# A change to a kernel

A Trainium2 kernel in raw Bass. Each change is traced through the code before it is run; then its result is given, and at the end why.

## The inputs

From the reference program:

~~~python
kernel_name = 'mk_dlrm_tower_d1_rec_r8_48d76f'
~~~

The reference program's inputs, by name, type and shape:

~~~text
dense_ctx: float32 [1024, 16]
ids: int32 [1024, 40]
tbl_0: float32 [1250, 64]
tbl_1: float32 [1250, 64]
tbl_2: float32 [1250, 64]
tbl_3: float32 [1000, 64]
tbl_4: float32 [125000, 64]
tbl_5: float32 [125000, 64]
tbl_6: float32 [1250, 64]
tbl_7: float32 [125000, 64]
tbl_8: float32 [1250, 64]
tbl_9: float32 [12500, 64]
tbl_10: float32 [12500, 64]
tbl_11: float32 [1250, 64]
tbl_12: float32 [12500, 64]
tbl_13: float32 [1000, 64]
tbl_14: float32 [12500, 64]
tbl_15: float32 [12500, 64]
tbl_16: float32 [12500, 64]
tbl_17: float32 [1000, 64]
tbl_18: float32 [12500, 64]
tbl_19: float32 [1000, 64]
tbl_20: float32 [1250, 64]
tbl_21: float32 [1000, 64]
tbl_22: float32 [1250, 64]
tbl_23: float32 [1250, 64]
tbl_24: float32 [1250, 64]
tbl_25: float32 [1250, 64]
tbl_26: float32 [1250, 64]
tbl_27: float32 [1000, 64]
tbl_28: float32 [1250, 64]
tbl_29: float32 [1250, 64]
tbl_30: float32 [1000, 64]
tbl_31: float32 [1250, 64]
tbl_32: float32 [1250, 64]
tbl_33: float32 [1250, 64]
tbl_34: float32 [1000, 64]
tbl_35: float32 [1250, 64]
tbl_36: float32 [1250, 64]
tbl_37: float32 [1000, 64]
tbl_38: float32 [1000, 64]
tbl_39: float32 [1000, 64]
W_top1: float32 [796, 512]
b_top1: float32 [512]
W_top2: float32 [512, 256]
b_top2: float32 [256]
W_top3: float32 [256, 1]
L0_rec_kernel: float32 [64, 780, 64]
~~~

## The kernel

This version passes the check below.

~~~python
from contextlib import ExitStack
import numpy as np
import concourse.bass as bass
from concourse import mybir
P = 128
FIELDS, EMBED, BATCH = 40, 64, 1024
DENSE, HID1, HID2 = 16, 512, 256
BLOCKS = FIELDS // 2
HALF = 512
HALVES = BATCH // HALF
BTILES = BATCH // P
QUAD = 4
GROUP = 16 * QUAD
CHUNK = 4
STEP_COLS = 2 * P
TABLE_ROWS = [1250, 1250, 1250, 1000, 125000, 125000, 1250, 125000, 1250, 12500, 12500, 1250, 12500, 1000,
              12500, 12500, 12500, 1000, 12500, 1000, 1250, 1000, 1250, 1250, 1250, 1250, 1250, 1000, 1250,
              1250, 1000, 1250, 1250, 1250, 1000, 1250, 1250, 1000, 1000, 1000]
HOT_BLOCKS = 2
HOT_FIELDS = 2 * HOT_BLOCKS
HOT_TILES = -(-min(TABLE_ROWS) // P)
SMALL = [f for f in range(FIELDS) if TABLE_ROWS[f] <= HOT_TILES * P][:HOT_FIELDS]
ORDER = SMALL + [f for f in range(FIELDS) if f not in SMALL]
RAW_RING, X_RING, Y_RING = 4, 2, 8
R_RING, HL_RING = 2, 2
def pair_index(i, j):
    return i * (2 * FIELDS - i - 1) // 2 + (j - i - 1)
def plan():
    steps, tiles = [], []
    for n in range(BLOCKS):
        if n % 2:
            steps.append(("diag", n, n, len(tiles)))
            tiles.append([(2 * n - 2, 2 * n - 1), (2 * n, 2 * n + 1)])
        for m in range(n):
            steps.append(("full", n, m, len(tiles)))
            tiles.append([(2 * m, 2 * n), (2 * m + 1, 2 * n)])
            tiles.append([(2 * m, 2 * n + 1), (2 * m + 1, 2 * n + 1)])
    return steps, tiles
STEPS, TILES = plan()
NSTEPS, NTILES = len(STEPS), len(TILES)
CHUNKS = NSTEPS // CHUNK
QUADS = -(-NTILES // QUAD)
GROUPS = -(-NTILES // GROUP)
DENSE_ROW = P - DENSE
SEL = 32 - 2
assert NSTEPS % CHUNK == 0
def z_row(q):
    return q // GROUP, 32 * (q % QUAD) + 2 * ((q % GROUP) // QUAD)
def sum_place(i):
    return QUAD * (i // HALVES) + QUAD + 1 + 2 * (i % HALVES)
AHEAD = 4
LOW = 4
MID = 6
def turn_steps():
    first = [next((s for s, x in enumerate(STEPS) if x[1] == n), 0) for n in range(BLOCKS)]
    out = [0, 0]
    for n in range(2, BLOCKS):
        ahead = 0 if n <= LOW else 2 if n < MID else AHEAD
        out.append(first[n] - ahead)
    return out
TURN = turn_steps()
LO_LATER = 2
LOW_AT = [min(TURN[n] + LO_LATER, next((s for s, q in enumerate(STEPS) if q[1] == n), 0)) for n in range(BLOCKS)]
X_POOL = 8
K_POOL = 10
CALM = 36
PER_STEP = 2
def gather_plan():
    out = [[] for _ in range(NSTEPS)]
    units = [(n, t, f) for n in range(HOT_BLOCKS + RAW_RING, BLOCKS) for t in range(BTILES) for f in range(2)]
    for s in range(NSTEPS):
        while units and TURN[units[0][0] - RAW_RING] <= s and (s < CALM or len(out[s]) < PER_STEP):
            out[s].append(units.pop(0))
    assert not units
    for s, us in enumerate(out):
        assert all(s < TURN[n] or s < CALM for n, _, _ in us)
    return out
GATHERS = gather_plan()
def build(nc, dense_t, ids, hot_ids, hot_tables, tables, w1, b1, w2, b2, w3, kstream, consts, out):
    F32, F32R, I32 = mybir.dt.float32, mybir.dt.float32r, mybir.dt.int32
    ALU, ACT = mybir.AluOpType, mybir.ActivationFunctionType
    with ExitStack() as ctx:
        def sb(name, shape, dt=F32):
            return ctx.enter_context(nc.sbuf_tensor(name, shape, dt))
        def sem(name):
            return ctx.enter_context(nc.semaphore(name))
        cst = sb("cst", [P, P + SEL + 32 + HOT_TILES])
        ident = cst[:, 0:P]
        sel = cst[:, P:P + SEL + 32]
        hot_row = cst[:, P + SEL + 32:]
        idx = sb("idx", [P, BTILES, FIELDS], I32)
        raw = sb("raw", [P, RAW_RING, BTILES, P])
        emb = sb("emb", [P, BLOCKS, BATCH])
        diag_emb = sb("diag_emb", [P, BATCH])
        x = sb("x", [P, X_RING, 2, BATCH], F32R)
        low = sb("low", [P, BATCH], F32R)
        k_raw = sb("k_raw", [P, R_RING, CHUNK, STEP_COLS])
        k_hi = sb("k_hi", [P, HL_RING, CHUNK, STEP_COLS], F32R)
        k_lo = sb("k_lo", [P, HL_RING, CHUNK, STEP_COLS], F32R)
        y = sb("y", [P, Y_RING, BATCH])
        with ExitStack() as early:
            def hot(name, shape, dt=F32):
                return early.enter_context(nc.sbuf_tensor(name, shape, dt))
            hot_raw = hot("hot_raw", [P, 2, HOT_TILES, EMBED])
            hot_idx = hot("hot_idx", [P, 2, BATCH], I32)
            hot_w = hot("hot_w", [P, 2, HOT_TILES, 2 * EMBED], F32R)
            onehot = hot("onehot", [P, 2, BATCH], F32R)
        z = sb("z", [P, GROUPS, BATCH])
        w3_sb = sb("w3_sb", [P, HID2 // P])
        b1_sb = sb("b1_sb", [P, HID1 // P])
        b2_sb = sb("b2_sb", [P, HID2 // P])
        out_sb = y[0:1, 0, :]
        w1_sb = raw[:, :, :, :].rearrange("p r t c -> p (r t c)")[:, 0:GROUPS * HID1].rearrange(
            "p (g n) -> p g n", g=GROUPS)
        w2_sb = emb[:, BLOCKS - 1, :].rearrange("p (k n) -> p k n", n=HID2)
        h1 = emb[:, 0:HID1 // P, :]
        h2 = emb[:, HID1 // P:HID1 // P + HID2 // P, :]
        prod = [ctx.enter_context(nc.psum_tensor(f"prod{i}", [P, BATCH], F32)) for i in range(2)]
        zsum = ctx.enter_context(nc.psum_tensor("zsum", [P, BATCH], F32))
        turned = ctx.enter_context(nc.psum_tensor("turned", [P, BATCH], F32))
        idx_in = sem("idx_in")
        const_in = sem("const_in")
        small_in = sem("small_in")
        w1_in = sem("w1_in")
        w2_in = sem("w2_in")
        gathered = [sem(f"gathered{i}") for i in range(RAW_RING)]
        hot_in = [sem(f"hot_in{i}") for i in range(2)]
        hot_hi = sem("hot_hi")
        hot_lo = sem("hot_lo")
        onehot_ready = sem("onehot_ready")
        onehot_used = sem("onehot_used")
        looked = [turned, prod[0], prod[1]]
        hot_low_saved = sem("hot_low_saved")
        hot_summed = sem("hot_summed")
        k_in = [sem(f"k_in{i}") for i in range(R_RING)]
        khi_ready = sem("khi_ready")
        klo_ready = sem("klo_ready")
        block_turned = sem("block_turned")
        emb_ready = sem("emb_ready")
        block_saved = sem("block_saved")
        xhi_ready = sem("xhi_ready")
        high_ready = sem("high_ready")
        low_ready = sem("low_ready")
        xlo_ready = sem("xlo_ready")
        prod_ready = sem("prod_ready")
        y_ready = sem("y_ready")
        half_summed = sem("half_summed")
        z_saved = sem("z_saved")
        h_acc = sem("h_acc")
        h_ready = sem("h_ready")
        out_done = sem("out_done")
        def steps_tiles(s):
            return STEPS[s][3] if s < NSTEPS else NTILES
        def tiles_before_block(n):
            return next((STEPS[s][3] for s in range(NSTEPS) if STEPS[s][1] >= n), NTILES)
        block = ctx.enter_context(nc.Block())
        @block.sync
        def _(sp):
            sp.dma_start(idx[:, :, :], ids.rearrange("(t p) f -> p t f", p=P)).then_inc(idx_in, 16)
            def load_hot(f):
                if f >= 2:
                    sp.wait_ge(onehot_ready, HOT_TILES * (f - 1))
                sp.dma_start(hot_raw[:, f % 2, :, :], hot_tables[f]).then_inc(hot_in[f % 2], 16)
                sp.dma_start(hot_idx[:, f % 2, :], hot_ids[f, :].partition_broadcast(P)).then_inc(hot_in[f % 2], 16)
            load_hot(0)
            sp.dma_start(cst[:, :], consts).then_inc(const_in, 16)
            load_hot(1)
            for c in range(CHUNKS):
                if c == R_RING:
                    for f in range(2, HOT_FIELDS):
                        load_hot(f)
                if c >= R_RING:
                    sp.wait_ge(klo_ready, c - R_RING + 1)
                for h in range(2):
                    sp.dma_start(k_raw[64 * h:64 * h + 64, c % R_RING, :, :],
                                 kstream[:, c, :, :]).then_inc(k_in[c % R_RING], 16)
                if c == 2:
                    sp.dma_start(w3_sb[:, :], w3).then_inc(small_in, 16)
                    sp.dma_start(b1_sb[:, :], b1).then_inc(small_in, 16)
                    sp.dma_start(b2_sb[:, :], b2).then_inc(small_in, 16)
            sp.wait_ge(block_turned, BLOCKS - HOT_BLOCKS)
            sp.dma_start(w1_sb, w1).then_inc(w1_in, 16)
            sp.dma_start(z[DENSE_ROW:P, GROUPS - 1, :], dense_t).then_inc(small_in, 16)
            sp.wait_ge(xlo_ready, 2 * (BLOCKS - HOT_BLOCKS))
            sp.dma_start(w2_sb, w2).then_inc(w2_in, 16)
            sp.wait_ge(h_ready, 2 * (HID1 // P + HID2 // P) + HALVES)
            sp.dma_start(out, out_sb).then_inc(out_done, 16)
            sp.wait_ge(out_done, 16)
        def split_weights(eng, c):
            eng.wait_ge(khi_ready, c + 1)
            eng.tensor_tensor(k_lo[:, c % HL_RING, :, :], k_raw[:, c % R_RING, :, :],
                              k_hi[:, c % HL_RING, :, :].bitcast(F32), ALU.subtract).then_inc(klo_ready, 1)
        def split_block(eng, n):
            eng.wait_ge(emb_ready, n + 1 - HOT_BLOCKS)
            eng.wait_ge(high_ready, n + 1 - HOT_BLOCKS)
            eng.tensor_tensor(low[:, :], emb[:, n, :], low[:, :].bitcast(F32), ALU.subtract).then_inc(low_ready, 1)
        @block.gpsimd
        def _(pool):
            def gather(n, t, f):
                field = ORDER[2 * n + f]
                pool.indirect_dma_start(
                    raw[:, (n - HOT_BLOCKS) % RAW_RING, t, EMBED * f:EMBED * (f + 1)], None, tables[field],
                    bass.IndirectOffsetOnAxis(ap=idx[:, t, field:field + 1], axis=0),
                ).then_inc(gathered[(n - HOT_BLOCKS) % RAW_RING], 16)
            pool.wait_ge(idx_in, 16)
            for n in range(HOT_BLOCKS, HOT_BLOCKS + RAW_RING):
                for t in range(BTILES):
                    for f in range(2):
                        gather(n, t, f)
            for s in range(NSTEPS):
                c = s // CHUNK + 1
                if s % CHUNK == 2 and max(2, K_POOL) <= c < CHUNKS:
                    split_weights(pool, c)
                for nn in range(X_POOL, BLOCKS):
                    if TURN[nn] == s:
                        split_block(pool, nn)
                for n, t, f in GATHERS[s]:
                    if (t, f) == (0, 0):
                        pool.wait_ge(block_turned, n + 1 - HOT_BLOCKS - RAW_RING)
                    gather(n, t, f)
        @block.tensor
        def _(pe):
            pe.wait_ge(const_in, 16)
            def turn(n):
                slot, turn_no = (n - HOT_BLOCKS) % RAW_RING, (n - HOT_BLOCKS) // RAW_RING
                pe.wait_ge(gathered[slot], 16 * 2 * BTILES * (turn_no + 1))
                if n:
                    pe.wait_ge(block_saved, n)
                for t in range(BTILES):
                    last = pe.transpose(turned[:, P * t:P * (t + 1)], raw[:, slot, t, :], ident)
                last.then_inc(block_turned, 1)
            def look_up(n):
                for i in range(2 * n, 2 * n + 2):
                    if i >= len(looked):
                        pe.wait_ge(hot_summed, i + 1 - len(looked))
                    pe.wait_ge(hot_lo, i + 1)
                    for t in range(HOT_TILES):
                        pe.wait_ge(onehot_ready, HOT_TILES * i + t + 1)
                        for h in range(HALVES):
                            cols = slice(HALF * h, HALF * (h + 1))
                            last = pe.matmul(looked[i % 3][:, cols], hot_w[:, i % 2, t, :], onehot[:, t % 2, cols],
                                             start=(t == 0), stop=(t == HOT_TILES - 1))
                        last.then_inc(onehot_used, 1)
            def product(q, passes):
                if q >= 2:
                    pe.wait_ge(y_ready, q - 1)
                acc = prod[q % 2]
                for i, (w, mov) in enumerate(passes):
                    for h in range(HALVES):
                        last = pe.matmul(acc[:, HALF * h:HALF * (h + 1)], w, mov[:, HALF * h:HALF * (h + 1)],
                                         start=(i == 0), stop=(i == len(passes) - 1))
                last.then_inc(prod_ready, 1)
            def reduce_quad(k, h):
                tiles = range(QUAD * k, min(QUAD * (k + 1), NTILES))
                g, slot = QUAD * k // GROUP, (QUAD * k % GROUP) // QUAD
                if slot == 0 and g:
                    pe.wait_ge(z_saved, HALVES * (g - 1) + h + 1)
                pe.wait_ge(y_ready, tiles[-1] + 1)
                for q in tiles:
                    c = 32 * (q % QUAD)
                    last = pe.matmul(zsum[c:c + 32, HALF * h:HALF * (h + 1)],
                                     sel[:, SEL - 2 * slot:SEL - 2 * slot + 32],
                                     y[:, q % Y_RING, HALF * h:HALF * (h + 1)],
                                     start=(slot == 0), stop=(q + QUAD >= min(NTILES, GROUP * (g + 1))),
                                     tile_position=(0, c))
                last.then_inc(half_summed, 1)
            def reduce_due(q, sums):
                while sum_place(sums) == q:
                    reduce_quad(sums // HALVES, sums % HALVES)
                    sums += 1
                return sums
            look_up(0)
            look_up(1)
            pe.wait_ge(hot_summed, HOT_FIELDS - 1)
            sums = 0
            for s, (kind, n, m, q) in enumerate(STEPS):
                for nn in range(2, BLOCKS):
                    if TURN[nn] == s:
                        turn(nn)
                c = s // CHUNK
                if s % CHUNK == 0:
                    pe.wait_ge(klo_ready, c + 1)
                if s == 0 or STEPS[s - 1][1] != n:
                    if n < HOT_BLOCKS:
                        pe.wait_ge(xhi_ready, 2 * (n + 1))
                    else:
                        pe.wait_ge(xlo_ready, 2 * (n - HOT_BLOCKS + 1))
                hi, lo = (k[:, c % HL_RING, s % CHUNK, :] for k in (k_hi, k_lo))
                if kind == "full":
                    for f in range(2):
                        cols = slice(P * f, P * (f + 1))
                        mov = x[:, n % X_RING, f, :]
                        product(q + f, [(hi[:, cols], mov), (lo[:, cols], mov)])
                        sums = reduce_due(q + f, sums)
                else:
                    passes = []
                    for f in range(2):
                        cols = slice(P * f, P * (f + 1))
                        mov = x[:, (n - 1 + f) % X_RING, 1, :]
                        passes += [(hi[:, cols], mov), (lo[:, cols], mov)]
                    product(q, passes)
                    sums = reduce_due(q, sums)
            while sums < HALVES * QUADS:
                reduce_quad(sums // HALVES, sums % HALVES)
                sums += 1
            pe.wait_ge(small_in, 16 * 4)
            pe.wait_ge(w1_in, 16)
            pe.wait_ge(w2_in, 16)
            banks = [prod[0][:, 0:HALF], prod[0][:, HALF:], prod[1][:, 0:HALF], prod[1][:, HALF:]]
            accs = 0
            def layer(w, src, rows, h, k_tiles, out_rows, need):
                nonlocal accs
                pe.wait_ge(*need)
                if accs >= 4:
                    pe.wait_ge(h_ready, accs - 3)
                for k in range(k_tiles):
                    last = pe.matmul(banks[accs % 4][0:out_rows, :], w[:, k, rows],
                                     src[:, k, HALF * h:HALF * (h + 1)], start=(k == 0), stop=(k == k_tiles - 1))
                last.then_inc(h_acc, 1)
                accs += 1
            for h in range(HALVES):
                for m in range(HID1 // P):
                    layer(w1_sb, z, slice(P * m, P * (m + 1)), h, GROUPS, P, (z_saved, HALVES * (GROUPS - 1) + h + 1))
            for h in range(HALVES):
                for m in range(HID2 // P):
                    layer(w2_sb, h1, slice(P * m, P * (m + 1)), h, HID1 // P, P, (h_ready, HID1 // P * (h + 1)))
            w3_v = w3_sb[:, :].rearrange("p (k o) -> p k o", o=1)
            for h in range(HALVES):
                layer(w3_v, h2, slice(0, 1), h, HID2 // P, 1, (h_ready, 2 * HID1 // P + HID2 // P * (h + 1)))
        @block.scalar
        def _(act):
            def split_k(c):
                act.wait_ge(k_in[c % R_RING], 32 * (c // R_RING + 1))
                if c >= HL_RING:
                    act.wait_ge(prod_ready, steps_tiles(CHUNK * (c - HL_RING + 1)))
                act.copy(k_hi[:, c % HL_RING, :, :], k_raw[:, c % R_RING, :, :]).then_inc(khi_ready, 1)
            def save_block(n):
                act.wait_ge(block_turned, n + 1 - HOT_BLOCKS)
                if n >= X_RING:
                    act.wait_ge(prod_ready, tiles_before_block(n - 1) + (n % 2 == 0))
                act.copy(low[:, :], turned[:, :]).then_inc(high_ready, 1)
                act.copy(emb[:, n, :], turned[:, :]).then_inc(emb_ready, 1)
                for f in range(2):
                    rows = slice(64 * f, 64 * f + 64)
                    act.copy(x[rows, n % X_RING, f, :], turned[rows, :]).then_inc(xhi_ready, 1)
                r = slice(64 * (n % 2), 64 * (n % 2) + 64)
                if n >= 2 and n % 2 == 0:
                    act.wait_ge(y_ready, tiles_before_block(n - 1) + 1)
                act.copy(diag_emb[r, :], turned[0:64, :]).then_inc(block_saved, 1)
            def save_low(n):
                act.wait_ge(low_ready, n + 1 - HOT_BLOCKS)
                for f in range(2):
                    act.copy(x[64 - 64 * f:128 - 64 * f, n % X_RING, f, :],
                             low[64 * f:64 * f + 64, :].bitcast(F32)).then_inc(xlo_ready, 1)
            def last_sum(i):
                return HALVES * (min(GROUP // QUAD * (i // HALVES + 1), QUADS) - 1) + i % HALVES
            def save_z(i):
                g, h = i // HALVES, slice(HALF * (i % HALVES), HALF * (i % HALVES + 1))
                act.wait_ge(half_summed, last_sum(i) + 1)
                rows = P if g < GROUPS - 1 else DENSE_ROW
                act.copy(z[0:rows, g, h], zsum[0:rows, h]).then_inc(z_saved, 1)
            def split_hot(f):
                act.wait_ge(hot_in[f % 2], 32 * (f // 2 + 1))
                if f >= 2:
                    act.wait_ge(onehot_used, HOT_TILES * (f - 1))
                act.copy(hot_w[:, f % 2, :, 0:EMBED], hot_raw[:, f % 2, :, :]).then_inc(hot_hi, 1)
            def save_hot(n):
                for f in range(2):
                    i = 2 * n + f
                    rows = slice(64 * f, 64 * f + 64)
                    if 1 < i + 1 < HOT_FIELDS:
                        split_hot(i + 1)
                    act.wait_ge(onehot_used, HOT_TILES * (i + 1))
                    act.copy(x[:, n % X_RING, f, :], looked[i % 3][:, :]).then_inc(xhi_ready, 1)
                    act.copy(emb[rows, n, :], looked[i % 3][64:128, :]).then_inc(hot_low_saved, 1)
                act.wait_ge(hot_summed, 2 * n + 1)
                act.copy(diag_emb[64 * (n % 2):64 * (n % 2) + 64, :], emb[0:64, n, :]).then_inc(block_saved, 1)
            split_hot(0)
            split_hot(1)
            save_hot(0)
            split_k(0)
            save_hot(1)
            split_k(1)
            groups = 0
            for s in range(NSTEPS):
                if s % CHUNK == 2 and s // CHUNK + 1 >= 2 and s // CHUNK + 1 < CHUNKS:
                    split_k(s // CHUNK + 1)
                for nn in range(2, BLOCKS):
                    if TURN[nn] == s:
                        save_block(nn)
                    if LOW_AT[nn] == s:
                        save_low(nn)
                while groups < HALVES * GROUPS and sum_place(last_sum(groups)) < steps_tiles(s + 1):
                    save_z(groups)
                    groups += 1
            while groups < HALVES * GROUPS:
                save_z(groups)
                groups += 1
            banks = [prod[0][:, 0:HALF], prod[0][:, HALF:], prod[1][:, 0:HALF], prod[1][:, HALF:]]
            accs = 0
            for dst, bias, mtiles in ((h1, b1_sb, HID1 // P), (h2, b2_sb, HID2 // P)):
                for h in range(HALVES):
                    for m in range(mtiles):
                        act.wait_ge(h_acc, accs + 1)
                        act.activation(dst[:, m, HALF * h:HALF * (h + 1)], banks[accs % 4], ACT.Relu,
                                       bias=bias[:, m:m + 1]).then_inc(h_ready, 1)
                        accs += 1
            for h in range(HALVES):
                act.wait_ge(h_acc, accs + 1)
                act.copy(out_sb[:, HALF * h:HALF * (h + 1)], banks[accs % 4][0:1, :]).then_inc(h_ready, 1)
                accs += 1
        @block.vector
        def _(dve):
            def multiply(q, e):
                dve.wait_ge(prod_ready, q + 1)
                if q >= Y_RING:
                    dve.wait_ge(half_summed, HALVES * ((q - Y_RING) // QUAD + 1))
                dve.tensor_tensor(y[:, q % Y_RING, :], prod[q % 2][:, :], e, ALU.mult).then_inc(y_ready, 1)
            def add_hot(i):
                rows = slice(64 * (i % 2), 64 * (i % 2) + 64)
                dve.wait_ge(hot_low_saved, i + 1)
                dve.tensor_tensor(emb[rows, i // 2, :], looked[i % 3][0:64, :], emb[rows, i // 2, :],
                                  ALU.add).then_inc(hot_summed, 1)
            dve.wait_ge(const_in, 16)
            for i in range(HOT_FIELDS):
                dve.wait_ge(hot_hi, i + 1)
                dve.tensor_tensor(hot_w[:, i % 2, :, EMBED:], hot_raw[:, i % 2, :, :],
                                  hot_w[:, i % 2, :, 0:EMBED].bitcast(F32), ALU.subtract).then_inc(hot_lo, 1)
                for t in range(HOT_TILES):
                    if i and t == 5:
                        add_hot(i - 1)
                    if HOT_TILES * i + t >= 2:
                        dve.wait_ge(onehot_used, HOT_TILES * i + t - 1)
                    dve.tensor_scalar(onehot[:, t % 2, :], hot_idx[:, i % 2, :], hot_row[:, t:t + 1], None,
                                      ALU.is_equal).then_inc(onehot_ready, 1)
            add_hot(HOT_FIELDS - 1)
            split_weights(dve, 0)
            split_weights(dve, 1)
            for s, (kind, n, m, q) in enumerate(STEPS):
                c = s // CHUNK + 1
                if s % CHUNK == 2 and 2 <= c < min(K_POOL, CHUNKS):
                    split_weights(dve, c)
                for nn in range(HOT_BLOCKS, X_POOL):
                    if TURN[nn] == s:
                        split_block(dve, nn)
                if kind == "full":
                    if m < HOT_BLOCKS:
                        dve.wait_ge(hot_summed, 2 * m + 2)
                    else:
                        dve.wait_ge(emb_ready, m + 1 - HOT_BLOCKS)
                    for f in range(2):
                        multiply(q + f, emb[:, m, :])
                else:
                    dve.wait_ge(block_saved, n + 1)
                    multiply(q, diag_emb[:, :])
def kernel(**inputs):
    import concourse.bacc as bacc
    from concourse.bass_utils import run_bass_kernel_spmd
    a = {k: np.asarray(v) for k, v in inputs.items()}
    K = a["L0_rec_kernel"]
    kstream = np.zeros((EMBED, NSTEPS, 2, 2, EMBED), K.dtype)
    def weights(i, j):
        a, b = ORDER[i], ORDER[j]
        return K[:, pair_index(a, b)] if a < b else K[:, pair_index(b, a)].T
    for s, (kind, n, m, q) in enumerate(STEPS):
        if kind == "full":
            for f in range(2):
                for r in range(2):
                    kstream[:, s, f, r] = weights(*TILES[q + f][r])
        else:
            for f in range(2):
                kstream[:, s, f, f] = weights(*TILES[q][f])
    kstream = kstream.reshape(EMBED, CHUNKS, CHUNK, STEP_COLS)
    W1 = a["W_top1"]
    w1 = np.zeros((P, GROUPS, HID1), W1.dtype)
    for q, pairs in enumerate(TILES):
        g, row = z_row(q)
        for r in range(2):
            w1[row + r, g] = W1[pair_index(*sorted(ORDER[i] for i in pairs[r]))]
    w1[DENSE_ROW:, GROUPS - 1] = W1[-DENSE:]
    consts = np.zeros((P, P + SEL + 32 + HOT_TILES), np.float32)
    consts[:, P + SEL + 32:] = np.arange(P * HOT_TILES).reshape(P, HOT_TILES)
    hot_tables = np.zeros((HOT_FIELDS, P * HOT_TILES, EMBED), K.dtype)
    for i, f in enumerate(SMALL):
        hot_tables[i, 0:TABLE_ROWS[f]] = a[f"tbl_{f}"]
    consts[:, 0:P] = np.eye(P, dtype=np.float32)
    for r in range(2):
        consts[64 * r:64 * r + 64, P + SEL + r] = 1.0
    def chunks(w, n):
        return np.ascontiguousarray(w.reshape(n, P, -1).transpose(1, 0, 2))
    arrays = {
        "dense_t": np.ascontiguousarray(a["dense_ctx"].T),
        "ids": a["ids"],
        "hot_ids": np.ascontiguousarray(a["ids"].T[SMALL]),
        "hot_tables": hot_tables.reshape(HOT_FIELDS, P, HOT_TILES, EMBED),
        "w1": w1,
        "b1": np.ascontiguousarray(a["b_top1"].reshape(-1, P).T),
        "w2": chunks(a["W_top2"], HID1 // P),
        "b2": np.ascontiguousarray(a["b_top2"].reshape(-1, P).T),
        "w3": np.ascontiguousarray(a["W_top3"].reshape(-1, P).T),
        "kstream": kstream,
        "consts": consts,
    }
    for f in ORDER[HOT_FIELDS:]:
        arrays[f"tbl_{f}"] = a[f"tbl_{f}"]
    nc = bacc.Bacc("TRN2", target_bir_lowering=False, num_devices=1)
    h = {k: nc.dram_tensor(k, v.shape, mybir.dt.from_np(v.dtype), kind="ExternalInput").ap()
         for k, v in arrays.items()}
    out = nc.dram_tensor("out", (BATCH, 1), mybir.dt.float32, kind="ExternalOutput").ap()
    build(nc, h["dense_t"], h["ids"], h["hot_ids"], h["hot_tables"],
          {f: h[f"tbl_{f}"] for f in ORDER[HOT_FIELDS:]}, h["w1"], h["b1"], h["w2"],
          h["b2"], h["w3"], h["kstream"], h["consts"], out.rearrange("b o -> o b"))
    got = run_bass_kernel_spmd(nc, [arrays], core_ids=[0])
    return got.results[0]["out"]
~~~

## The check

Each version is built for the chip and then run in the instruction-level simulator with its race detector on. The run must end, and the outputs must be finite and agree with the reference within bounds. A version can fail by a data race, a semaphore race, a deadlock, NaN or inf, wrong values, a read of memory that it has not written, or a refusal by the build. The simulator fills memory that was never written with NaN and refuses most reads of bytes that still belong to an earlier tile. The race detector takes semaphore waits and drains, with what follows from them, as order. Queue order serves between TensorE's matmuls and transposes, except in the row-tile case below; on another engine it does not order a compute instruction's write after an earlier compute instruction's read, whatever the distance. It also counts as data races, when nothing orders them, two engines on one PSUM bank and 32-partition quadrant, reads included; two matmuls from different row tiles of one tiling mode into one bank and quadrant; and two Pool instructions in which different Q7 cores both read or both write the same 16 partitions, the cores being counted from each operand's start partition. A wait on an engine's compute instruction covers its earlier compute instructions. Most reads of SBUF or PSUM bytes last written under another tensor's name are refused, padding included.

## Change 1, to the kernel above

~~~diff
--- before.py
+++ after.py
@@ -11,7 +11,7 @@
 BTILES = BATCH // P
 QUAD = 4
 GROUP = 16 * QUAD
-CHUNK = 4
+CHUNK = 2
 STEP_COLS = 2 * P
 TABLE_ROWS = [1250, 1250, 1250, 1000, 125000, 125000, 1250, 125000, 1250, 12500, 12500, 1250, 12500, 1000,
               12500, 12500, 12500, 1000, 12500, 1000, 1250, 1000, 1250, 1250, 1250, 1250, 1250, 1000, 1250,
@@ -21,8 +21,9 @@
 HOT_TILES = -(-min(TABLE_ROWS) // P)
 SMALL = [f for f in range(FIELDS) if TABLE_ROWS[f] <= HOT_TILES * P][:HOT_FIELDS]
 ORDER = SMALL + [f for f in range(FIELDS) if f not in SMALL]
-RAW_RING, X_RING, Y_RING = 4, 2, 8
-R_RING, HL_RING = 2, 2
+RAW_RING, X_RING, Y_RING = 4, 3, 8
+KPOS = 1
+R_RING, HL_RING = 2, 3
 def pair_index(i, j):
     return i * (2 * FIELDS - i - 1) // 2 + (j - i - 1)
 def plan():
@@ -49,20 +50,21 @@
 def sum_place(i):
     return QUAD * (i // HALVES) + QUAD + 1 + 2 * (i % HALVES)
 AHEAD = 4
-LOW = 4
-MID = 6
+EARLY = [2,2,1,3,4,6]
 def turn_steps():
     first = [next((s for s, x in enumerate(STEPS) if x[1] == n), 0) for n in range(BLOCKS)]
     out = [0, 0]
     for n in range(2, BLOCKS):
-        ahead = 0 if n <= LOW else 2 if n < MID else AHEAD
+        ahead = EARLY[n - 2] if n - 2 < len(EARLY) else AHEAD
         out.append(first[n] - ahead)
     return out
 TURN = turn_steps()
 LO_LATER = 2
 LOW_AT = [min(TURN[n] + LO_LATER, next((s for s, q in enumerate(STEPS) if q[1] == n), 0)) for n in range(BLOCKS)]
-X_POOL = 8
-K_POOL = 10
+FIRST = [next((s for s, q in enumerate(STEPS) if q[1] == n), 0) for n in range(BLOCKS)]
+DIAG_AT = [FIRST[n] if n % 2 == 0 else max(LOW_AT[n], FIRST[n - 1] + 1) for n in range(BLOCKS)]
+X_POOL = 10
+K_POOL = 26
 CALM = 36
 PER_STEP = 2
 def gather_plan():
@@ -137,7 +139,7 @@
         klo_ready = sem("klo_ready")
         block_turned = sem("block_turned")
         emb_ready = sem("emb_ready")
-        block_saved = sem("block_saved")
+        diag_saved = sem("diag_saved")
         xhi_ready = sem("xhi_ready")
         high_ready = sem("high_ready")
         low_ready = sem("low_ready")
@@ -187,6 +189,8 @@
             sp.dma_start(out, out_sb).then_inc(out_done, 16)
             sp.wait_ge(out_done, 16)
         def split_weights(eng, c):
+            if c == K_POOL:
+                eng.wait_ge(klo_ready, c)
             eng.wait_ge(khi_ready, c + 1)
             eng.tensor_tensor(k_lo[:, c % HL_RING, :, :], k_raw[:, c % R_RING, :, :],
                               k_hi[:, c % HL_RING, :, :].bitcast(F32), ALU.subtract).then_inc(klo_ready, 1)
@@ -208,8 +212,8 @@
                     for f in range(2):
                         gather(n, t, f)
             for s in range(NSTEPS):
-                c = s // CHUNK + 1
-                if s % CHUNK == 2 and max(2, K_POOL) <= c < CHUNKS:
+                c = s // CHUNK + HL_RING - 1
+                if s % CHUNK == KPOS and K_POOL <= c < CHUNKS:
                     split_weights(pool, c)
                 for nn in range(X_POOL, BLOCKS):
                     if TURN[nn] == s:
@@ -224,8 +228,10 @@
             def turn(n):
                 slot, turn_no = (n - HOT_BLOCKS) % RAW_RING, (n - HOT_BLOCKS) // RAW_RING
                 pe.wait_ge(gathered[slot], 16 * 2 * BTILES * (turn_no + 1))
-                if n:
-                    pe.wait_ge(block_saved, n)
+                if n == HOT_BLOCKS:
+                    pe.wait_ge(hot_summed, HOT_FIELDS)
+                else:
+                    pe.wait_ge(xhi_ready, 2 * n)
                 for t in range(BTILES):
                     last = pe.transpose(turned[:, P * t:P * (t + 1)], raw[:, slot, t, :], ident)
                 last.then_inc(block_turned, 1)
@@ -314,13 +320,15 @@
                 if accs >= 4:
                     pe.wait_ge(h_ready, accs - 3)
                 for k in range(k_tiles):
+                    if w is w1_sb and k == k_tiles - 1:
+                        pe.wait_ge(z_saved, HALVES * (GROUPS - 1) + h + 1)
                     last = pe.matmul(banks[accs % 4][0:out_rows, :], w[:, k, rows],
                                      src[:, k, HALF * h:HALF * (h + 1)], start=(k == 0), stop=(k == k_tiles - 1))
                 last.then_inc(h_acc, 1)
                 accs += 1
             for h in range(HALVES):
                 for m in range(HID1 // P):
-                    layer(w1_sb, z, slice(P * m, P * (m + 1)), h, GROUPS, P, (z_saved, HALVES * (GROUPS - 1) + h + 1))
+                    layer(w1_sb, z, slice(P * m, P * (m + 1)), h, GROUPS, P, (z_saved, HALVES * (GROUPS - 1)))
             for h in range(HALVES):
                 for m in range(HID2 // P):
                     layer(w2_sb, h1, slice(P * m, P * (m + 1)), h, HID1 // P, P, (h_ready, HID1 // P * (h + 1)))
@@ -337,16 +345,18 @@
             def save_block(n):
                 act.wait_ge(block_turned, n + 1 - HOT_BLOCKS)
                 if n >= X_RING:
-                    act.wait_ge(prod_ready, tiles_before_block(n - 1) + (n % 2 == 0))
+                    act.wait_ge(prod_ready, tiles_before_block(n - X_RING + 1) + ((n - X_RING) % 2 == 0))
+                if n > HOT_BLOCKS:
+                    act.wait_ge(xlo_ready, 2 * (n - HOT_BLOCKS))
                 act.copy(low[:, :], turned[:, :]).then_inc(high_ready, 1)
                 act.copy(emb[:, n, :], turned[:, :]).then_inc(emb_ready, 1)
                 for f in range(2):
                     rows = slice(64 * f, 64 * f + 64)
                     act.copy(x[rows, n % X_RING, f, :], turned[rows, :]).then_inc(xhi_ready, 1)
-                r = slice(64 * (n % 2), 64 * (n % 2) + 64)
+            def save_diag(n):
                 if n >= 2 and n % 2 == 0:
                     act.wait_ge(y_ready, tiles_before_block(n - 1) + 1)
-                act.copy(diag_emb[r, :], turned[0:64, :]).then_inc(block_saved, 1)
+                act.copy(diag_emb[64 * (n % 2):64 * (n % 2) + 64, :], emb[0:64, n, :]).then_inc(diag_saved, 1)
             def save_low(n):
                 act.wait_ge(low_ready, n + 1 - HOT_BLOCKS)
                 for f in range(2):
@@ -373,23 +383,27 @@
                     act.wait_ge(onehot_used, HOT_TILES * (i + 1))
                     act.copy(x[:, n % X_RING, f, :], looked[i % 3][:, :]).then_inc(xhi_ready, 1)
                     act.copy(emb[rows, n, :], looked[i % 3][64:128, :]).then_inc(hot_low_saved, 1)
-                act.wait_ge(hot_summed, 2 * n + 1)
-                act.copy(diag_emb[64 * (n % 2):64 * (n % 2) + 64, :], emb[0:64, n, :]).then_inc(block_saved, 1)
             split_hot(0)
             split_hot(1)
             save_hot(0)
-            split_k(0)
             save_hot(1)
-            split_k(1)
+            for c in range(HL_RING - 1):
+                split_k(c)
+            for n in range(HOT_BLOCKS):
+                act.wait_ge(hot_summed, 2 * n + 1)
+                save_diag(n)
             groups = 0
             for s in range(NSTEPS):
-                if s % CHUNK == 2 and s // CHUNK + 1 >= 2 and s // CHUNK + 1 < CHUNKS:
-                    split_k(s // CHUNK + 1)
+                if s % CHUNK == KPOS and s // CHUNK + HL_RING - 1 < CHUNKS:
+                    split_k(s // CHUNK + HL_RING - 1)
                 for nn in range(2, BLOCKS):
                     if TURN[nn] == s:
                         save_block(nn)
                     if LOW_AT[nn] == s:
                         save_low(nn)
+                for nn in range(HOT_BLOCKS, BLOCKS):
+                    if DIAG_AT[nn] == s:
+                        save_diag(nn)
                 while groups < HALVES * GROUPS and sum_place(last_sum(groups)) < steps_tiles(s + 1):
                     save_z(groups)
                     groups += 1
@@ -434,11 +448,11 @@
                     dve.tensor_scalar(onehot[:, t % 2, :], hot_idx[:, i % 2, :], hot_row[:, t:t + 1], None,
                                       ALU.is_equal).then_inc(onehot_ready, 1)
             add_hot(HOT_FIELDS - 1)
-            split_weights(dve, 0)
-            split_weights(dve, 1)
+            for c in range(HL_RING - 1):
+                split_weights(dve, c)
             for s, (kind, n, m, q) in enumerate(STEPS):
-                c = s // CHUNK + 1
-                if s % CHUNK == 2 and 2 <= c < min(K_POOL, CHUNKS):
+                c = s // CHUNK + HL_RING - 1
+                if s % CHUNK == KPOS and c < K_POOL:
                     split_weights(dve, c)
                 for nn in range(HOT_BLOCKS, X_POOL):
                     if TURN[nn] == s:
@@ -451,7 +465,7 @@
                     for f in range(2):
                         multiply(q + f, emb[:, m, :])
                 else:
-                    dve.wait_ge(block_saved, n + 1)
+                    dve.wait_ge(diag_saved, n + 1)
                     multiply(q, diag_emb[:, :])
 def kernel(**inputs):
     import concourse.bacc as bacc
~~~

### Trace

1. The diff, hunk by hunk.
 - CHUNK 4→2; X_RING 2→3; HL_RING 2→3; KPOS = 1. These alter k_raw, k_hi, k_lo and x.
 - `EARLY` replaces LOW/MID in TURN; DIAG_AT is new; X_POOL 8→10, K_POOL 10→26.
 - Semaphore `block_saved` becomes `diag_saved`.
 - `split_weights` gains a klo_ready wait at c == K_POOL; the loop conditions on Pool, Vector and Scalar change.
 - `turn` waits on hot_summed or xhi_ready before writing PSUM `turned`.
 - Layer 1 waits for z_saved 12 first, and for 13+h only before its last k.
 - `save_block` gets a new prod_ready count and an xlo_ready wait; `save_diag` is split off and reads emb rather than PSUM.
 - `save_hot` loses its diag copy, and the split_k calls move after both `save_hot` calls.

2. Shapes and space. NSTEPS = 190 + 10 = 200, CHUNKS = 100, NTILES = 390, so the assert holds. Bytes per partition: x 16384→24576 (+8192), k_raw 8192→4096, k_hi and k_lo 8192→6144 each (−8192 in all). The total is unchanged. z (7·4096 = 28672) still spans exactly the early region (4096+8192+8192+8192).

3. Schedule. first[n] for n = 2..10 is 2, 4, 8, 12, 18, 24, 32, 40, 50. TURN for 2..10 is 0, 2, 7, 9, 14, 18, 28, 36, 46. LOW_AT for 2..9 is 2, 4, 8, 11, 16, 20, 30, 38. DIAG_AT for 2..9 is 2, 4, 8, 11, 18, 20, 32, 38. In `gather_plan`, block 13 starts at TURN[9] = 36, two per step, done at 43, before TURN[13] = 80; block 19 starts at 108, before 176. Both asserts hold.

4. Weight rings. Does k_hi slot c%3 get overwritten too soon? `split_k(3)` at s=3 waits prod_ready ≥ steps_tiles(2) = 3, which is tiles 0..2 of chunk 0. In the middle, c=26 at s=49 waits for chunk 23; at the end, c=99 at s=195 waits for chunk 96. k_lo follows through khi_ready. k_raw: the load of chunk c waits klo_ready ≥ c−1, so chunk c−2 is split. The slots are protected.

5. klo_ready has two producers. Vector stops at c=25 (s=47), leaving 26. Pool starts at c=26 (s=49) after `eng.wait_ge(klo_ready, c)`, so its increments come after Vector's. low_ready changes producers at n=10: Pool waits emb_ready 9 from `save_block(10)`, which waited xlo_ready 16, hence low_ready 8 from Vector. Neither count is ambiguous.

6. x ring of three. `save_block(n)` waits prod_ready ≥ tiles_before_block(n−2) + ((n−3)%2==0). n=3: 0+1 = 1, the diagonal tile 0, the only reader of block 0's x. n=4: 3, all of block 1. n=5: blocks up to 2 plus the diagonal of 3, which reads block 2. n=2 uses fresh slot 2. The matching increments all belong to steps before TURN[n], so no wait points forward.

7. `low` is overwritten by `save_block(n)` after `save_low(n−1)` read it on Scalar, where queue order does not suffice. The new xlo_ready ≥ 2(n−2) closes it. Could Scalar wait for its own later instruction? LOW_AT[2] = TURN[3] = 2, but the loop runs nn=2's `save_low` before nn=3's `save_block`; the others are strictly earlier (8<9, 11<14, 16<18).

8. PSUM `turned`. Block 2 waits hot_summed 4: `add_hot(3)` waited hot_low_saved 4, so Scalar's and Vector's reads of `looked[0]` are finished. Block n>2 waits xhi_ready 2n, that is 4 + 2(n−2): block n−1's last copy out of `turned`. The diagonal copy no longer reads `turned`, so no bank conflict follows. prod[0] and prod[1] keep the hot_summed 3 wait before step 0.

9. `save_diag(n)` reads emb written by Scalar itself. The Trainium skill states for VectorE that the drain does not make a same-engine read-after-write safe, so a wait is worth finding. `save_low(n)` stands earlier (LOW_AT ≤ DIAG_AT, and it comes first within a step) and waits low_ready, whose producer waited emb_ready for n. Hot blocks wait hot_summed 1 and 3, the sums of fields 0 and 2, exactly rows 0:64.

10. diag_emb reuse. Even n waits y_ready for the diagonal tile of n−1. Odd n writes rows 64:128, last read by the diagonal of n−2; the earlier `save_diag(n−1)` in the same queue already waited on that y_ready. Vector waits diag_saved n+1, and the order of saves is ascending.

11. emb[:,19] is also w2_sb. Sync issues w2 after xlo_ready 36, which `save_low(19)` completes at s=178, while `save_diag(19)` reads emb[0:64,19] just after it. Can the DMA overwrite it first? Sync has by then passed the load of chunk 99, with klo_ready ≥ 98; that needs khi_ready 98 from `split_k(97)` at s=191, later in Scalar's queue than s=178. A wait on that instruction covers the earlier copy. The suspicion closes. The later h1/h2 writes over emb[:,0:6] come after h_acc, which needs z_saved 12 or more, also past those reads.

12. Layer 1. z_saved 12 covers groups 0..5 in both halves; `w is w1_sb` is true for layer 1 and the wait for 13+h precedes k=6. prod banks are free because `reduce_quad` on the last quad waited y_ready 390. Scalar may still read zsum meanwhile, in other banks. The dense rows come under small_in 64.

13. Deadlock walk. Before the loop, Scalar's `save_hot` calls need no k chunk, and chunks 0 and 1 load without waits. s=0: turn(2), save_block(2), split_block(2) on Vector. s=2: turn(3) needs xhi_ready 6 from step 0; `save_low(2)` needs Vector step 0; `save_diag(2)` needs tile 0. s=4: xlo_ready 4 and diag_saved 4 come from Scalar's own step 4. Generic odd s: `split_k` waits for products through s−2. Diagonal steps 12, 24, 40 find DIAG_AT 11, 20, 38. Pool's gathers of block 6 at s=0 wait block_turned 1, set at s=0. No wait reaches a later step.

14. Every suspicion closed on a printed line. The riskiest new access is `save_diag(19)` reading emb[0:64,19] against the w2 load, closed by sync's klo_ready wait for chunk 99; next is Scalar's self-wait on xlo_ready, closed by loop order. The arithmetic is unchanged, with the same operands in the same passes. The forecast is a pass.

Verdict before the run: it passes the check (chance of passing: 90 in 100).

### Result

The version passed the check.

## Why change 1 passed

A near version failed with a semaphore race:

~~~text
SemaphoreRace: Pool (I-983) increments semaphore 120:klo_ready from 26 to 27 and is not ordered after SP (I-147)'s wait for it >= 26, which can be met by DVE (I-5971) (incremented it to 26) and also by this update: on hardware the wait may pass after either.
~~~

From that version to this one:

~~~diff
--- before.py
+++ after.py
@@ -190,4 +190,6 @@
             sp.wait_ge(out_done, 16)
         def split_weights(eng, c):
+            if c == K_POOL:
+                eng.wait_ge(klo_ready, c)
             eng.wait_ge(khi_ready, c + 1)
             eng.tensor_tensor(k_lo[:, c % HL_RING, :, :], k_raw[:, c % R_RING, :, :],
~~~

The risky place is the hand-over of `klo_ready` from Vector to Pool. With `K_POOL = 26`, Vector makes increments 1 to 26 (c = 0..25, the last at s = 47) and Pool makes those from c = 26 on, first at s = 49. For chunk 27, sync waits `sp.wait_ge(klo_ready, c - R_RING + 1)`, that is 26, meant as proof that Vector has split chunk 25, whose `k_raw` slot 1 the load then overwrites.

Without the added lines Pool waited only `khi_ready` 27. That comes from `split_k(26)`, which needs products through chunk 23 and the load of chunk 26, and so `klo_ready` 25. None of this covers Vector's 26th increment. The near version's message says exactly that: SP (I-147)'s wait for 26 can be met by DVE (I-5971) or by Pool (I-983). On hardware the load could then overwrite chunk 25 before it is split (not run).

`if c == K_POOL:` with `eng.wait_ge(klo_ready, c)` holds Pool's first split until all 26 Vector increments are in, so Vector's alone can bring the count to 26. The rule is that an increment which a `>=` wait does not count does no harm to it if it is ordered after the wait or after the increments that the wait counts. The `low_ready` hand-over at n = 10 is closed by Scalar's `act.wait_ge(low_ready, n + 1 - HOT_BLOCKS)` in `save_low(9)`, which stands before `save_block(10)` in its queue, and Pool waits for `emb_ready` 9 from `save_block(10)`.

The trace in hindsight. The forecast was right. Step 5 decided it: it counted Vector's 26 increments, found Pool's start at c = 26, and closed the change of producer with `eng.wait_ge(klo_ready, c)`, the line that the near version lacks. Step 14 ranked `save_diag(19)` against the w2 load as riskiest; the near version's run points to the hand-over of step 5 instead. The pass agrees with the closings of the `low`, `turned` and `diag_emb` reuse and with the deadlock walk of step 13, as far as the simulator checks them. No step rested on left-out lines.

To carry over. When a ring or chunk change moves the point where one engine takes over a semaphore's increments from another, check that the second engine's first increment is ordered after the first engine's last, or after every wait that the first engine's increments are meant to meet, and that waits on other data do not merely come close to that order.
